# A change to a kernel

A Trainium2 kernel in raw Bass. Each change is traced through the code before it is run; then its result is given, and at the end why.

## The inputs

From the reference program:

~~~python
kernel_name = 'mk_flamingo_gated_d1_seqx_r8_277a4f'
~~~

The reference program's inputs, by name, type and shape:

~~~text
x: float32 [8, 256, 256]
ctx_2048: float32 [8, 64, 256]
g_xattn: float32 [1]
g_ffn: float32 [1]
L0_xattn_ln_w: float32 [256]
L0_xattn_ln_b: float32 [256]
L0_xattn_wq: float32 [2048, 256]
L0_xattn_wq_scale: float32 []
L0_xattn_q_in_scale: float32 [256]
L0_xattn_wqx: float32 [2048, 256]
L0_xattn_wqx_scale: float32 []
L0_xattn_qx_in_scale: float32 [256]
L0_xattn_wk: float32 [1024, 256]
L0_xattn_wk_scale: float32 []
L0_xattn_k_in_scale: float32 [256]
L0_xattn_wv: float32 [1024, 256]
L0_xattn_wv_scale: float32 []
L0_xattn_v_in_scale: float32 [256]
L0_xattn_w_kv_x: float32 [2048, 256]
L0_xattn_qln_w: float32 [128]
L0_xattn_qln_b: float32 [128]
L0_xattn_kln_w: float32 [128]
L0_xattn_kln_b: float32 [128]
L0_xattn_qxln_w: float32 [128]
L0_xattn_qxln_b: float32 [128]
L0_xattn_kxln_w: float32 [128]
L0_xattn_kxln_b: float32 [128]
L0_xattn_wproj: float32 [256, 4096]
L0_xattn_proj_w_scale: float32 []
L0_xattn_proj_in_scale: float32 []
L0_xattn_proj_smooth: float32 [4096]
L0_ffn_gate_w: float32 [8, 256]
L0_ffn_w1: float32 [8, 256, 176]
L0_ffn_w3: float32 [8, 256, 176]
L0_ffn_w2: float32 [8, 176, 256]
L0_ffn_sw1: float32 [256, 352]
L0_ffn_sw3: float32 [256, 352]
L0_ffn_sw2: float32 [352, 256]
~~~

## The kernel

This version passes the check below. Parts that the changes do not touch are left out, as marked.

~~~python
import math
from contextlib import ExitStack
import concourse.bass as bass
from concourse import mybir
F32 = mybir.dt.float32
F16 = mybir.dt.float16
BF16 = mybir.dt.bfloat16
U16 = mybir.dt.uint16
ALU = mybir.AluOpType
ACT = mybir.ActivationFunctionType
AX = mybir.AxisListType
P = 128
B, S, SC, H = 8, 256, 64, 256
G, HPG, D = 8, 2, 128
NH = G * HPG
HC = H // P
ST = S // P
E, I, SHARED = 8, 176, 352
# ... lines 19 to 23 left out
CU = 2
UNITS = FC // CU
STEPS = B * G
# ... lines 27 to 30 left out
NT = B * ST
# ... lines 32 to 35 left out
WSCALE = 256.0
Q8 = 1.0 / 256.0
FP8MAX = 448.0 * Q8
PSCALE, VSCALE = 1024.0, 64.0
RNE7 = 1.5 * 2.0 ** 30
HOLDS = 3
FRONT_G = 2
TAIL_G = 6
WQ, WQX, WK, WKX, WVX, WV, WB = 0, 256, 512, 640, 768, 896, 1024
# ... lines 45 to 50 stand in the diff
def build(nc, x, wallT, wpT, w1T, w3T, w2s, gateT, ctxT, vecs, scal, ident, expert_rows, out):
    ctx = ExitStack()
    with ctx:
        def sb(name, shape, dt):
# ... lines 55 to 62 stand in the diff
        stage = sb("stage", [P, 2, HC, WB], F32)
        vec = sb("vec", [P, NVEC], F32)
        scl = sb("scl", [P, 8], F32)
        idt = sb("idt", [P, P], F32)
        qmap = sb("qmap", [P, 4], F32)
# ... lines 68 to 96 left out
        zf = sb("zf", [P, ST, H], F32)
        lnT = z
# ... lines 99 to 101 left out
        raw = sb("raw", [P, 2, NU, D], F32)
        sq = sb("sq", [P, 2, NU, D], F32)
        ss = sb("ss", [P, 2, NU], F32)
        var = sb("var", [P, 2, NU], F32)
# ... lines 106 to 124 stand in the diff
        assert 3 * WF + EC * P <= HC * G * WB
# ... lines 126 to 131 left out
        UW = CU * P
        UN = HC * UW + HC * UW + CU * H
        fstage = [sq_flat[:, 0:UN], raw_flat[:, 0:UN]]
        q_flat = qT[:, :, :, :, :].rearrange("p a k h s -> p a (k h s)")
# ... lines 136 to 143 stand in the diff
        small = sq_flat[:, UN:UN + 8 * te]
# ... lines 145 to 150 left out
        ld_w = [sem("ld_w0"), sem("ld_w1")]
        ld_ffn = [sem("ld_ffn0"), sem("ld_ffn1")]
        exps_set, tanh_done, consts = sem("exps_set"), sem("tanh_done"), sem("consts")
        w_summed, w_scaled, w_centred, w_hi_done, w_lo_done = (sem("w_" + n) for n in (
            "summed", "scaled", "centred", "hi_done", "lo_done"))
        ctx_hi_done = sem("ctx_hi_done")
# ... lines 157 to 170 stand in the diff
        f_stored = [sem("f_stored0"), sem("f_stored1")]
        def done(eng, s, step):
            if isinstance(step, int) and step < 0:
                return
            eng.wait_ge(s, step + 1)
        def live(step, steps=STEPS):
            return not isinstance(step, int) or 0 <= step < steps
        def tile(buf, i):
# ... lines 179 to 184 stand in the diff
        def unit_parts(u, w1, w3, w2):
# ... lines 186 to 190 left out
            s0, d0 = 2 * HC * UW, u * CU * H
# ... lines 192 to 197 left out
        def _(sp):
            xt = x.rearrange("(t p) h -> p t h", p=P)
            sp.dma_start(xs[:, 0:ST, :], xt[:, 0:ST, :]).then_inc(ld_x0, 16)
# ... lines 201 to 215 stand in the diff
                    dst = fstage[u % 2][:, k * HC * UW:(k + 1) * HC * UW].rearrange("p (c n) -> p c n", c=HC)[:, :, 0:n]
                    sp.dma_start(dst, srcw[:, u * UW:u * UW + n].rearrange("(c p) n -> p c n", p=P)).then_inc(ld_ffn[u % 2], 16)
            def load_down(u):
                for j in range(u * CU, u * CU + CU):
                    rows = min(P, IT - j * P)
# ... lines 221 to 236 stand in the diff
                load_down(u)
# ... lines 238 to 246 left out
        def _(pe):
            def split3(o, lh, ll, rh, rl_, start=True, stop=True):
                nc.tensor.matmul(o, lh, rh, start=start, stop=False)
                nc.tensor.matmul(o, lh, rl_, start=False, stop=False)
                return nc.tensor.matmul(o, ll, rh, start=False, stop=stop)
            def proj(o, kind, rows, col, n):
                for c in range(HC):
                    l = xq[:, kind, c, rows]
# ... lines 255 to 261 stand in the diff
                                                   idt[:, :])
                last.then_inc(s, 1)
            def tick(b, g):
                n0 = b * G + g
                wcol = g * WB
                def par(lag):
                    return (g - lag) % 2
# ... lines 269 to 288 left out
                def project_q(n, t):
                    o, s = (A0, mm_q0) if t == 0 else (A1, mm_q1)
                    if t == 0:
                        done(pe, fr_xq, b)
                        if isinstance(b, int):
                            pe.wait_ge(w_lo_done, g + 1)
# ... lines 295 to 304 stand in the diff
                    last.then_inc(s, 1)
# ... lines 306 to 312 left out
                def project_x(n):
                    done(pe, fr_cx, b)
                    done(pe, a_q1, n)
                    for c in range(HC):
                        wh, wl = (w[:, c, wcol + WKX:wcol + WV] for w in (w_hi, w_lo))
                        ch, cl = (x_[:, c, :, :].rearrange("p a n -> p (a n)") for x_ in (cx_hi, cx_lo))
# ... lines 319 to 379 stand in the diff
                        done(pe, d_x1, b - 2 if g < LAGS else b - 1)
                    for j in range(2 * HPG):
                        for t in range(ST):
                            row = (j // HPG) * NH + og * HPG + j % HPG
                            last = nc.tensor.matmul(JB[:, t * H:(t + 1) * H], cq[:, p, j, t * P:(t + 1) * P], wp[:, row, :],
                                                    start=(og == 0 and j == 0 and t == 0),
                                                    stop=(og == G - 1 and j == 2 * HPG - 1), skip_group_check=True)
# ... lines 387 to 450 stand in the diff
            for g in range(G):
                tick(0, g)
# ... lines 453 to 455 left out
            def logits(t0, t1, bank):
                for t in range(t0, t1):
                    r = slice(t * P, (t + 1) * P)
                    for c in range(HC):
                        last = split3(bank[:, t * E:(t + 1) * E], zT_hi[:, c, r], zT_lo[:, c, r], gate_hi[:, c, :],
                                      gate_lo[:, c, :], start=(c == 0), stop=(c == HC - 1))
                return last
# ... lines 463 to 466 left out
            def ffn_up(blk, j, weights_next=False):
# ... lines 468 to 488 left out
                up((A0, A1)[j % 2], w1_hi, w1_lo).then_inc(f_h, 1)
                done(pe, f_a, m - 2)
                up(A1 if first and j == 0 else (S0, S1)[j % 2], w3_hi, w3_lo, weights_next).then_inc(f_g, 1)
            def ffn_down(m, j, blk=0):
                n = P if j < FC - 1 else FLAST
# ... lines 494 to 504 stand in the diff
                    begin, end = j == 0 and t % 2 == 0, j == FC - 1
# ... lines 506 to 556 left out
        def _(act):
# ... lines 558 to 567 stand in the diff
            def scale(k):
                act.wait_ge(ld_w[k % 2], 16 * (k // 2 + 1))
# ... lines 570 to 582 left out
            def tick(b, g):
                n0 = b * G + g
                def par(lag):
                    return (g - lag) % 2
# ... lines 587 to 603 left out
                def read_x(n, p):
# ... lines 605 to 608 left out
                    nc.scalar.activation(vx_hi[:, g, :], A1[:, D:2 * D], ACT.Copy, scale=VSCALE / WSCALE).then_inc(a_x, 1)
                def key_maps(n, p):
# ... lines 611 to 635 stand in the diff
                    for j in range(HPG * ST):
                        last = nc.scalar.activation(probx[:, p, j, :], S0[:, j * SC:(j + 1) * SC], ACT.Exp,
# ... lines 638 to 677 stand in the diff
                        ffn_tick(0, 3)
# ... lines 679 to 702 stand in the diff
# ... lines 703 to 753 left out
        def _(dve):
# ... lines 755 to 799 left out
            def tail1(tb):
# ... lines 801 to 807 stand in the diff
            def sum_heads(k):
                dve.wait_ge(ld_w[k % 2], 16 * (k // 2 + 1))
# ... lines 810 to 816 left out
            def centre(k, c):
                dve.wait_ge(w_summed, 2 * k + 2)
                for q, (w, m0, n) in enumerate(((WQ, 0, HPG), (WQX, HPG, HPG), (WK, 2 * HPG, 1), (WKX, 2 * HPG + 1, 1))):
                    hd = stage[:, k % 2, c, w:w + n * D].rearrange("p (h d) -> p h d", d=D)
                    mean = msum[:, c, m0:m0 + n].rearrange("p (h o) -> p h o", o=1).to_broadcast([P, n, D])
                    scale = WSCALE if w == WKX else vec[:, C_INS + 2 * q + c:C_INS + 2 * q + c + 1]
# ... lines 823 to 840 left out
            def tick(b, g):
                n0 = b * G + g
                def par(lag):
                    return (g - lag) % 2
                def maxima(n, p, k):
# ... lines 846 to 848 left out
                    if k == 0:
# ... lines 850 to 861 stand in the diff
                    nc.vector.scalar_tensor_tensor(v_lo[:, g, :, :], ov[:, :, 1, :], vscale[:, 0:1], v_hi[:, g, :, :], ALU.mult,
                                                   ALU.subtract).then_inc(d_v, 1)
                def low_vx(n):
                    done(dve, a_x, n)
# ... lines 866 to 875 stand in the diff
                    done(dve, g_u, n - 2)
                    nc.vector.tensor_reduce(ss[:, p, 0:UK], sq[:, p, 0:UK, :], AX.X, ALU.add).then_inc(d_ssq, 1)
# ... lines 878 to 881 left out
                def variances(n, p):
                    done(dve, a_x, n)
                    nc.vector.tensor_reduce(ss[:, p, UK:NU], sq[:, p, UK:NU, :], AX.X, ALU.add).then_inc(d_ss, 1)
                    done(dve, d_ss, n)
                    nc.vector.scalar_tensor_tensor(var[:, p, UK:NU], ss[:, p, UK:NU], 1.0 / D, epsw[:, UK:NU], ALU.mult, ALU.add
                                                   ).then_inc(d_var, 1)
# ... lines 888 to 893 stand in the diff
                    nc.vector.tensor_scalar(cq[:, p, :, :], yb[:, p, :, :], FP8MAX, -FP8MAX, ALU.min, ALU.max).then_inc(d_clip, 1)
                    done(dve, d_clip, n)
                    bits = cq[:, p, :, :].bitcast(U16)
                    nc.vector.tensor_scalar(bits, bits, RNE7, RNE7, ALU.add, ALU.subtract).then_inc(d_rnd, 1)
# ... lines 898 to 900 left out
                tail = live(n0) and live(b - 1, B)
                preps = prep_at.get(g, ()) if isinstance(b, int) and b == 0 else ()
                if isinstance(n0, int) and n0 >= STEPS:
                    if g == 0:
                        for k in range(2): read_q(n0 - 1, par(1), k)
# ... lines 906 to 917 stand in the diff
                        maxima(n0 - 1, par(1), 2)
                        round_out(n0 - 4, par(4))
# ... lines 920 to 932 stand in the diff
# ... lines 933 to 937 left out
                if tail and g == LAGS: residual(b - 1)
# ... lines 939 to 948 stand in the diff
# ... lines 949 to 952 left out
# ... lines 953 to 961 stand in the diff
# ... lines 962 to 968 left out
                    if g == G - 1:
                        done(dve, mm_x, n0)
# ... lines 971 to 977 stand in the diff
            front1(0)
            nc.vector.memset(raw[:, :, UKX, :], 0.0)
# ... lines 980 to 1042 left out
            def best(k_, t0, t1, k):
# ... lines 1044 to 1049 left out
                src = lg[:, r, :] if k == 0 else rest
# ... lines 1051 to 1059 left out
            def weights(k_, t0, t1):
# ... lines 1061 to 1072 left out
                nc.vector.tensor_tensor(cw2[:, r, E:2 * E], w, cwh[:, r, :], ALU.subtract).then_inc(f_cw, 1)
            def ffn_tick(blk, j):
                m = blk * FC + j
                n = P if j < FC - 1 else FLAST
# ... lines 1077 to 1083 stand in the diff
                            last.then_inc(f_out, 1)
# ... lines 1085 to 1131 left out
        def _(pool):
# ... lines 1133 to 1147 left out
            def tail(tb):
# ... lines 1149 to 1151 left out
            def prepare(k):
                pool.wait_ge(w_hi_done, k + 1)
                w = slice(k * WB, (k + 1) * WB)
                nc.gpsimd.tensor_tensor(w_lo[:, :, w], stage[:, k % 2, :, :], w_hi[:, :, w], ALU.subtract).then_inc(w_lo_done, 1)
            def tick(b, g):
                n0 = b * G + g
                def par(lag):
# ... lines 1159 to 1169 stand in the diff
                    done(pool, s_var, n)
                    rsqrt(rstd[:, p, u], var[:, p, u], w).then_inc(s_rstd, 1)
                    done(pool, s_rstd, n)
                    nc.gpsimd.tensor_tensor(raw[:, p, u, :], raw[:, p, u, :],
                                            rstd[:, p, u].rearrange("p (u o) -> p u o", o=1).to_broadcast([P, w, D]),
                                            ALU.mult).then_inc(s_done, 1)
# ... lines 1176 to 1181 stand in the diff
                if g == 1 and live(n0): front(b + 1, 1)
                for k in preps[-1:]:
                    prepare(k)
                if live(n0):
                    if g == 0: front(b + 1, 0)
                    if g == LAGS and live(b - 1, B): tail(b - 1)
# ... lines 1188 to 1200 left out
            def ffn_tick(blk, j):
                m = blk * FC + j
                n = P if j < FC - 1 else FLAST
# ... lines 1204 to 1211 stand in the diff
                ffn_tick(0, j)
# ... lines 1213 to 1219 left out
def kernel(**inputs):
# ... lines 1221 to 1242 left out
    arrays = {
# ... lines 1244 to 1246 left out
        "w2s": np.concatenate([ffn("sw2")[:C0 * P], ffn("w2").reshape(E * I, H), ffn("sw2")[C0 * P:]], axis=0),
        "gateT": ffn("gate_w").T, "ctxT": a["ctx_2048"].reshape(B * SC, H).T, "vecs": vecs, "scal": scal,
# ... lines 1249 to 1255 stand in the diff
    r = run_bass_kernel_spmd(nc, [arrays], core_ids=[0])
    return r.results[0]["out"].reshape(B, S, H)
~~~

## The check

Each version is built for the chip and then run in the instruction-level simulator with its race detector on. The run must end, and the outputs must be finite and agree with the reference within bounds. A version can fail by a data race, a semaphore race, a deadlock, NaN or inf, wrong values, a read of memory that it has not written, or a refusal by the build. The simulator fills memory that was never written with NaN and refuses most reads of bytes that still belong to an earlier tile.

## Change 1, to the kernel above

~~~diff
--- before.py
+++ after.py
@@ -45,6 +45,10 @@
 NORM = 6
 UQ, UK, UKX, NU = 0, ST * 2 * HPG, ST * 2 * HPG + ST, ST * 2 * HPG + ST + 1
 KT = S + SC
+PJ = HPG * ST
+PSELF = ST * PJ * P
+PCOLS = 2 * PSELF + 2 * PJ * SC
+PX0 = 2 * PSELF // P
 C_LNW, C_LNB, C_INS, C_QW, C_KW, C_QXW, C_KXW, C_SM = 0, 2, 4, 12, 14, 16, 18, 20
 NVEC = C_SM + 2 * NH
 S_WQ, S_WQX, S_WK, S_WV, S_PIN, S_PW, S_GX, S_GF = range(8)
@@ -55,8 +59,8 @@
             return ctx.enter_context(nc.sbuf_tensor(name, shape, dt))
         def sem(name):
             return ctx.enter_context(nc.semaphore(name))
-        A0, A1, T0, T1, S0, S1, VB, JB = (ctx.enter_context(nc.psum_tensor(n, [P, 512], F32))
-                                          for n in ("A0", "A1", "T0", "T1", "S0", "S1", "VB", "JB"))
+        A0, A1, T0, XB, S0, S1, VB, JB = (ctx.enter_context(nc.psum_tensor(n, [P, 512], F32))
+                                          for n in ("A0", "A1", "T0", "XB", "S0", "S1", "VB", "JB"))
         w_hi = sb("w_hi", [P, HC, G * WB], F16)
         w_lo = sb("w_lo", [P, HC, G * WB], F16)
         wp = sb("wp", [P, 2 * NH, H], F16)
@@ -106,19 +110,20 @@
         rstd = sb("rstd", [P, 2, NU], F32)
         qT = sb("qT", [P, 2, 2, HPG, S], F32)
         kT = sb("kT", [P, 2, KT], F32)
-        prob = sb("prob", [P, 2, HPG * ST, S], F32)
+        prob = sb("prob", [P, 2, ST, HPG * ST, P], F32)
         probx = sb("probx", [P, 2, HPG * ST, SC], F32)
         nmx = sb("nmx", [P, 2, 8], F32)
         lsum = sb("lsum", [P, 2, 8], F32)
         rl = sb("rl", [P, 2, 8], F32)
-        pT = sb("pT", [P, 2, 5, HPG * S], F16)
+        psrc = sb("psrc", [P, 2, PCOLS], F16)
+        pT = sb("pT", [P, 2, PCOLS // P, P], F16)
         v_hi = sb("v_hi", [P, G, ST, D], F16)
         v_lo = sb("v_lo", [P, G, ST, D], F16)
         vx_hi = sb("vx_hi", [P, G, D], F16)
         vx_lo = sb("vx_lo", [P, G, D], F16)
         yb = sb("yb", [P, 2, 2 * HPG, S], BF16)
         cq = yb[:, :, :, :].bitcast(F16)
-        ctx_f = prob[:, 0, :, :].rearrange("p a s -> p (a s)").rearrange("p (c n) -> p c n", c=HC)
+        ctx_f = prob[:, 0, :, :, :].rearrange("p k j s -> p (k j s)").rearrange("p (c n) -> p c n", c=HC)
         zT_hi, zT_lo = (stage[:, k, :, :].rearrange("p c n -> p (c n)").bitcast(F16).rearrange("p (c n) -> p c n", c=HC)
                         for k in range(2))
         WF = HC * FC * P
@@ -136,8 +141,7 @@
         act_s = q_flat[:, 0, :].rearrange("p (k n) -> p k n", k=2)
         act_a = q_flat[:, 1, :].rearrange("p (k n) -> p k n", k=2)
         act_b = zq[:, :, :, :].rearrange("p k c s -> p (k c s)").bitcast(F32).rearrange("p (k n) -> p k n", k=2)
-        a_hi = pT[:, 0, 0:3, :]
-        a_lo = pT[:, 1, 0:3, :]
+        a_hi, a_lo = (pT[:, k, 0:12, :].rearrange("p (k a) s -> p k (a s)", k=3) for k in range(2))
         yout = v_lo[:, :, :, :].rearrange("p g t d -> p (g t d)").bitcast(F32)[:, 0:BT * H].rearrange("p (t h) -> p t h", h=H)
         cwT = v_hi[:, :, :, :].rearrange("p g t d -> p (g t d)")[0:2 * E, 0:NT * P]
         te = NT * E
@@ -157,14 +161,15 @@
         fr_st, fr_var, fr_rs, fr_sub, fr_z1, fr_z2, fr_T, fr_ln, fr_y, fr_q, fr_xq, fr_cx = (sem("fr_" + n) for n in (
             "st", "var", "rs", "sub", "z1", "z2", "T", "ln", "y", "q", "xq", "cx"))
         ta_st, ta_var, ta_rs, ta_sub, ta_z, ta_T, ta_hi, ta_lo = (sem("ta_" + n) for n in ("st", "var", "rs", "sub", "z", "T", "hi", "lo"))
-        mm_q0, mm_q1, mm_kv, mm_x, mm_qT, mm_qxT, mm_kT, mm_s0, mm_s1, mm_sx, mm_p0, mm_p1, mm_px, mm_core, mm_xo_half, \
-            mm_xo, mm_out = (sem("mm_" + n) for n in "q0 q1 kv x qT qxT kT s0 s1 sx p0 p1 px core xo_half xo out".split())
-        a_q0, a_q1, a_kv, a_x, a_kT, a_e0, a_e1, a_ex, a_p0, a_p1, a_px, a_core, a_xo = (
-            sem("a_" + n) for n in "q0 q1 kv x kT e0 e1 ex p0 p1 px core xo".split())
-        d_v, d_vx, d_ss, d_var, d_qT, d_qxT, d_m0, d_m1, d_mx, d_rl, d_p0, d_p1, d_px, d_clip, d_rnd, d_cq, d_x1 = (
-            sem("d_" + n) for n in "v vx ss var qT qxT m0 m1 mx rl p0 p1 px clip rnd cq x1".split())
-        d_ssq, d_varq = sem("d_ssq"), sem("d_varq")
-        g_rstdq, g_uq, g_rstd, g_u, g_norm = (sem("g_" + n) for n in "rstdq uq rstd u norm".split())
+        mm_q0, mm_q1, mm_kv, mm_x, mm_qT, mm_qxT, mm_kT, mm_s0, mm_s1, mm_sx, mm_core, mm_xo, mm_out = (
+            sem("mm_" + n) for n in "q0 q1 kv x qT qxT kT s0 s1 sx core xo out".split())
+        ld_pT = sem("ld_pT")
+        a_q0, a_q1, a_kv, a_x, a_kT, a_e0, a_e1, a_ex, a_ph, a_core, a_xo = (
+            sem("a_" + n) for n in "q0 q1 kv x kT e0 e1 ex ph core xo".split())
+        d_v, d_vx, d_ss, d_var, d_qT, d_qxT, d_m0, d_m1, d_mx, d_rl, d_clip, d_rnd, d_cq, d_x1 = (
+            sem("d_" + n) for n in "v vx ss var qT qxT m0 m1 mx rl clip rnd cq x1".split())
+        d_ssq, d_varq, d_ls = sem("d_ssq"), sem("d_varq"), sem("d_ls")
+        g_rstdq, g_uq, g_rstd, g_u, g_norm, g_pl = (sem("g_" + n) for n in "rstdq uq rstd u norm pl".split())
         f_whi, f_wlo, f_lgm, f_lgr, f_lg, f_rt, f_ex, f_cwm, f_cw, f_cwT, f_cwTs, f_h, f_g, f_bc, f_silu, f_a, f_b, f_ahi, \
             f_alo, f_y, f_out = (sem("f_" + n) for n in (
                 "whi wlo lgm lgr lg rt ex cwm cw cwT cwTs h g bc silu a b ahi alo y out").split())
@@ -179,6 +184,8 @@
             return buf[:, i, :] if isinstance(i, int) else buf[:, bass.ds(i, 1), :].rearrange("p a h -> p (a h)")
         def cols(buf, start, n):
             return buf[:, :, start:start + n] if isinstance(start, int) else buf[:, :, bass.ds(start, n)]
+        def pair(p):
+            return psrc[:, p, 2 * PSELF:].rearrange("p (j k c) -> p j k c", k=2, c=SC)
         prep_at = {0: (1, 2)} | {g: (g + 2,) for g in range(1, G - 2)}
         def routed(j):
             return C0 <= j < C0 + EC
@@ -201,15 +208,25 @@
             sp.dma_start(vec[:, :], vecs).then_inc(ld_vec, 16)
             sp.dma_start(scl[:, :], scal.to_broadcast([P, 8])).then_inc(ld_vec, 16)
             sp.dma_start(idt[:, :], ident).then_inc(ld_vec, 16)
-            for k in range(G):
+            def load_stage(k):
+                if k >= 2:
+                    sp.wait_ge(w_lo_done, k - 1)
+                sp.dma_start(stage[:, k % 2, :, :], wallT[:, k * WB:(k + 1) * WB].rearrange("(c p) n -> p c n", p=P)
+                             ).then_inc(ld_w[k % 2], 16)
+            def flip(n, p):
+                done(sp, g_pl, n)
+                done(sp, mm_xo, n - 2)
+                sp.dma_start_transpose(pT[:, p, :, :], psrc[:, p, :]).then_inc(ld_pT, 16)
+            for k in range(G - 1):
                 if k == 2:
                     sp.dma_start(ctx_f, ctxT.rearrange("(c p) n -> p c n", p=P)).then_inc(ld_ctx, 16)
                     sp.dma_start(gate_f[:, :, :], gateT.rearrange("(c p) e -> p c e", p=P)).then_inc(ld_ctx, 16)
                     sp.dma_start(xs[:, ST:B * ST, :], xt[:, ST:B * ST, :]).then_inc(ld_x, 16)
-                if k >= 2:
-                    sp.wait_ge(w_lo_done, k - 1)
-                sp.dma_start(stage[:, k % 2, :, :], wallT[:, k * WB:(k + 1) * WB].rearrange("(c p) n -> p c n", p=P)
-                             ).then_inc(ld_w[k % 2], 16)
+                load_stage(k)
+            flip(0, 0)
+            load_stage(G - 1)
+            for n in range(1, STEPS - G):
+                flip(n, n % 2)
             def load_up(u):
                 n = min(UW, IT - u * UW)
                 for k, srcw in enumerate((w1T, w3T)):
@@ -221,16 +238,22 @@
                     c0 = 2 * HC * UW + (j % CU) * H
                     sp.dma_start(fstage[u % 2][0:rows, c0:c0 + H], w2s[j * P:j * P + rows, :]).then_inc(ld_ffn[u % 2], 16)
             assert 2 * HC * UW <= NU * D
+            for n in range(STEPS - G, STEPS - 4):
+                flip(n, n % 2)
             sp.wait_ge(d_ss, STEPS - 1)
             load_up(0)
+            flip(STEPS - 4, 0)
             sp.wait_ge(mm_kT, STEPS - 1)
             load_up(1)
             sp.wait_ge(mm_x, STEPS)
             sp.dma_start(sel, expert_rows).then_inc(ld_rows, 16)
             sp.wait_ge(d_ss, STEPS)
             load_down(0)
+            flip(STEPS - 3, 1)
             sp.wait_ge(mm_kT, STEPS)
             load_down(1)
+            flip(STEPS - 2, 0)
+            flip(STEPS - 1, 1)
             for u in range(2, UNITS):
                 sp.wait_ge(f_wlo, u - 1)
                 load_up(u)
@@ -255,7 +278,7 @@
                     nc.tensor.matmul(o, l, w_hi[:, c, col:col + n], start=(c == 0), stop=False)
                     last = nc.tensor.matmul(o, l, w_lo[:, c, col:col + n], start=False, stop=(c == HC - 1))
                 return last
-            def transpose_tokens(src, s, bank=A1):
+            def transpose_tokens(src, s, bank=XB):
                 for c in range(HC):
                     for t in range(ST):
                         last = nc.tensor.transpose(bank[:, c * S + t * P:c * S + (t + 1) * P], src[:, t, c * P:(c + 1) * P],
@@ -295,10 +318,6 @@
                         done(pe, d_v, n - 1)
                     else:
                         done(pe, d_vx, n - 1)
-                        if g == FRONT_G + 1:
-                            done(pe, fr_ln, b + 1)
-                        if g == TAIL_G + 1:
-                            done(pe, ta_lo, b - 1)
                     r = slice(t * P, (t + 1) * P)
                     for k, w in enumerate((WQ, WQX)):
                         last = proj(o[:, k * HPG * D:(k + 1) * HPG * D], k, r, wcol + w, HPG * D)
@@ -319,61 +338,36 @@
                         last = split3(A1[:, 0:2 * D], ch, cl, wh, wl, start=(c == 0), stop=(c == HC - 1))
                     last.then_inc(mm_x, 1)
                 def transpose_q(n, p, k):
-                    o, s = (T1, mm_qT) if k == 0 else (T0, mm_qxT)
                     if k == 0:
                         done(pe, g_uq, n)
-                        done(pe, d_p1, n - 3)
+                        done(pe, a_kT, n - 1)
                     else:
-                        done(pe, d_px, n - 3)
+                        done(pe, d_qT, n)
                     for h in range(HPG):
                         for t in range(ST):
-                            last = nc.tensor.transpose(o[:, h * S + t * P:h * S + (t + 1) * P],
+                            last = nc.tensor.transpose(T0[:, h * S + t * P:h * S + (t + 1) * P],
                                                        raw[:, p, UQ + t * 2 * HPG + k * HPG + h, :], idt[:, :])
-                    last.then_inc(s, 1)
+                    last.then_inc((mm_qT, mm_qxT)[k], 1)
                 def transpose_k(n, p):
                     done(pe, g_u, n)
-                    done(pe, d_qT, n)
+                    done(pe, d_qxT, n)
                     for t in range(ST):
-                        nc.tensor.transpose(T1[:, t * P:(t + 1) * P], raw[:, p, UK + t, :], idt[:, :])
-                    nc.tensor.transpose(T1[:, S:KT], raw[0:SC, p, UKX, :], idt[0:SC, 0:SC]).then_inc(mm_kT, 1)
-                def transpose_p(n, p, k):
-                    o, s = (T0, mm_p0) if k == 0 else (T1, mm_p1)
-                    if k == 0:
-                        done(pe, g_norm, n)
-                        if live(n + 2):
-                            done(pe, d_qxT, n + 2)
-                        else:
-                            done(pe, d_px, n - 1)
-                    elif live(n + 2):
-                        done(pe, a_kT, n + 2)
-                    else:
-                        done(pe, d_p1, n - 1)
-                    for j in range(HPG * ST):
-                        last = nc.tensor.transpose(o[:, j * P:(j + 1) * P], prob[:, p, j, k * P:(k + 1) * P], idt[:, :])
-                    last.then_inc(s, 1)
-                def transpose_px(n, p):
-                    done(pe, d_p0, n)
-                    for h in range(HPG):
-                        both = probx[:, p, h * ST:(h + 1) * ST, :].rearrange("p t c -> p (t c)")
-                        last = nc.tensor.transpose(T0[:, h * P:(h + 1) * P], both, idt[:, :])
-                    last.then_inc(mm_px, 1)
+                        nc.tensor.transpose(T0[:, t * P:(t + 1) * P], raw[:, p, UK + t, :], idt[:, :])
+                    nc.tensor.transpose(T0[:, S:KT], raw[0:SC, p, UKX, :], idt[0:SC, 0:SC]).then_inc(mm_kT, 1)
                 def pv_core(n, p, vg):
-                    done(pe, d_p0, n); done(pe, d_p1, n)
-                    done(pe, a_xo, n - 1)
+                    pe.wait_ge(ld_pT, (n + 1) * 16)
+                    done(pe, a_core, n - 1)
                     for t in range(ST):
-                        last = split3(VB[:, :], v_hi[:, vg, t, :], v_lo[:, vg, t, :], pT[:, p, t, :], pT[:, p, ST + t, :],
+                        hi, lo = (pT[:, p, k * 2 * PJ + t * PJ:k * 2 * PJ + (t + 1) * PJ, :].rearrange("p j s -> p (j s)")
+                                  for k in range(2))
+                        last = split3(VB[:, :], v_hi[:, vg, t, :], v_lo[:, vg, t, :], hi, lo,
                                       start=(t == 0), stop=(t == ST - 1))
                     last.then_inc(mm_core, 1)
-                def pv_cross(n, p, vg, t):
-                    if t == 0:
-                        done(pe, d_px, n)
-                        done(pe, a_core, n)
-                    else:
-                        done(pe, mm_xo_half, n)
-                    r = slice(t * SC, (t + 1) * SC)
-                    o = VB[:, :].rearrange("p (h t s) -> p h t s", h=HPG, t=ST)[:, :, t, :]
-                    hi, lo = (pT[r, p, 4, i * HPG * P:(i + 1) * HPG * P] for i in range(2))
-                    split3(o, vx_hi[r, vg, :], vx_lo[r, vg, :], hi, lo).then_inc((mm_xo_half, mm_xo)[t], 1)
+                def pv_cross(n, p, vg):
+                    done(pe, a_xo, n - 1)
+                    both = pT[:, p, PX0:PX0 + PJ, :].rearrange("p j s -> p (j s)")
+                    nc.tensor.matmul(XB[:, :], vx_hi[:, vg, :], both, start=True, stop=False)
+                    nc.tensor.matmul(XB[:, :], vx_lo[0:SC, vg, :], both[0:SC], start=False, stop=True).then_inc(mm_xo, 1)
                 def project_out(n, p, og):
                     done(pe, d_cq, n)
                     if og == 0:
@@ -387,64 +381,55 @@
                     last.then_inc(mm_out, 1)
                 if isinstance(n0, int) and n0 >= STEPS:
                     if g == 0:
-                        pv_cross(n0 - 5, par(5), (g - 5) % G, 1)
+                        transpose_q(n0 - 1, par(1), 0)
                         done(pe, ta_lo, B - 2)
                         done(pe, d_v, STEPS - 1)
-                        logits(0, 5, A0)
-                        for k in range(2): transpose_q(n0 - 1, par(1), k)
+                        logits(0, 7, A0)
+                        transpose_q(n0 - 1, par(1), 1)
+                        logits(7, NT - ST, A0).then_inc(f_lgm, 1)
                         scores_cross(n0 - 2, par(2))
-                        logits(5, NT - ST, A0).then_inc(f_lgm, 1)
-                        transpose_p(n0 - 3, par(3), 0)
                         transpose_k(n0 - 1, par(1))
                         pv_core(n0 - 4, par(4), (g - 4) % G)
-                        transpose_p(n0 - 3, par(3), 1)
-                        transpose_px(n0 - 3, par(3))
+                        pv_cross(n0 - 4, par(4), (g - 4) % G)
                         for h in range(HPG): scores_self(n0 - 1, par(1), h)
                         project_out(n0 - 5, par(5), (g - 5) % G)
-                        for t in range(ST): pv_cross(n0 - 4, par(4), (g - 4) % G, t)
                         scores_cross(n0 - 1, par(1))
                         ffn_up(0, 0)
                         return
-                    if g == 1: transpose_p(n0 - 3, par(3), 0)
-                    if g == 2: transpose_px(n0 - 3, par(3))
-                    if live(n0 - 4): pv_core(n0 - 4, par(4), (g - 4) % G)
-                    if g == 1:
-                        transpose_p(n0 - 3, par(3), 1)
-                        transpose_px(n0 - 3, par(3))
+                    if live(n0 - 4):
+                        pv_core(n0 - 4, par(4), (g - 4) % G)
+                        pv_cross(n0 - 4, par(4), (g - 4) % G)
                     project_out(n0 - 5, par(5), (g - 5) % G)
-                    if live(n0 - 4):
-                        for t in range(ST): pv_cross(n0 - 4, par(4), (g - 4) % G, t)
-                    if g == 1:
-                        for k in range(2): transpose_p(n0 - 2, par(2), k)
                     if g <= C0 + 1: ffn_up(0, g)
                     return
                 if live(n0): project_q(n0, 0)
-                if live(n0 - 5): pv_cross(n0 - 5, par(5), (g - 5) % G, 1)
                 if live(n0 - 1): transpose_q(n0 - 1, par(1), 0)
+                if g == FRONT_G and live(n0):
+                    done(pe, fr_z2, b + 1)
+                    done(pe, a_xo, n0 - 5)
+                    transpose_tokens(z, fr_T)
+                if g == TAIL_G and live(n0) and live(b - 1, B):
+                    done(pe, ta_z, b - 1)
+                    done(pe, a_xo, n0 - 5)
+                    transpose_tokens(zf, ta_T)
+                if live(n0): project_q(n0, 1)
                 if live(n0 - 1): transpose_q(n0 - 1, par(1), 1)
-                if live(n0): project_q(n0, 1)
                 if live(n0): project_kv(n0)
-                if live(n0 - 3): transpose_p(n0 - 3, par(3), 0)
+                if live(n0 - 4): pv_core(n0 - 4, par(4), (g - 4) % G)
                 if live(n0): project_x(n0)
                 if live(n0 - 1): transpose_k(n0 - 1, par(1))
                 if live(n0 - 2): scores_cross(n0 - 2, par(2))
-                if live(n0 - 4): pv_core(n0 - 4, par(4), (g - 4) % G)
-                if live(n0 - 3): transpose_p(n0 - 3, par(3), 1)
-                if live(n0 - 3): transpose_px(n0 - 3, par(3))
-                if g == FRONT_G and live(n0):
-                    done(pe, d_vx, n0)
-                    done(pe, fr_z2, b + 1)
-                    transpose_tokens(z, fr_T)
-                if g == TAIL_G and live(n0) and live(b - 1, B):
-                    done(pe, d_vx, n0)
-                    done(pe, ta_z, b - 1)
-                    transpose_tokens(zf, ta_T)
+                if live(n0 - 4):
+                    if g == FRONT_G:
+                        done(pe, fr_ln, b + 1)
+                    if g == TAIL_G and live(b - 1, B):
+                        done(pe, ta_lo, b - 1)
+                    pv_cross(n0 - 4, par(4), (g - 4) % G)
                 for h in range(HPG):
                     if live(n0 - 1): scores_self(n0 - 1, par(1), h)
                 if isinstance(n0, int) and n0 == LAGS:
                     pe.wait_ge(ld_wp, 16)
                 if live(n0 - LAGS): project_out(n0 - LAGS, par(LAGS), (g - LAGS) % G)
-                if live(n0 - 4): pv_cross(n0 - 4, par(4), (g - 4) % G, 0)
             pe.wait_ge(ld_vec, 48)
             done(pe, fr_z2, 0)
             transpose_tokens(z, fr_T)
@@ -494,11 +479,11 @@
                 done(pe, f_alo, m)
                 if j == 0:
                     if isinstance(m, int) and m == 0:
-                        done(pe, d_p1, STEPS - 1); done(pe, d_px, STEPS - 1)
+                        done(pe, a_kT, STEPS - 1); done(pe, a_xo, STEPS - 1)
                     else:
                         done(pe, f_out, blk * 2 - 1)
                 for t in range(BT):
-                    o = (T0, T1)[t // 2][:, (t % 2) * H:(t % 2 + 1) * H]
+                    o = (T0, XB)[t // 2][:, (t % 2) * H:(t % 2 + 1) * H]
                     r = slice(t * P, (t + 1) * P)
                     wh, wl = w2_hi[0:n, j * H:(j + 1) * H], w2_lo[0:n, j * H:(j + 1) * H]
                     ah, al = a_hi[0:n, j % 3, r], a_lo[0:n, j % 3, r]
@@ -558,10 +543,10 @@
             def front_ln(fb):
                 done(act, fr_T, fb)
                 for c in range(HC):
-                    last = nc.scalar.activation(lnT[:, c, :], A1[:, c * S:(c + 1) * S], ACT.Identity,
+                    last = nc.scalar.activation(lnT[:, c, :], XB[:, c * S:(c + 1) * S], ACT.Identity,
                                                 bias=vec[:, C_LNB + c:C_LNB + c + 1], scale=vec[:, C_LNW + c:C_LNW + c + 1])
                 last.then_inc(fr_ln, 1)
-            def tail_high(tb, bank=A1):
+            def tail_high(tb, bank=XB):
                 done(act, ta_T, tb)
                 nc.scalar.activation(cols(zT_hi, tb * S, S), bank[:, :].rearrange("p (c s) -> p c s", c=HC), ACT.Copy
                                      ).then_inc(ta_hi, 1)
@@ -611,25 +596,23 @@
                     done(act, mm_kT, n)
                     done(act, mm_sx, n - 2)
                     for k, w in ((slice(0, S), C_KW), (slice(S, KT), C_KXW)):
-                        last = nc.scalar.activation(kT[:, p, k], T1[:, k], ACT.Identity, bias=vec[:, w + 1:w + 2],
+                        last = nc.scalar.activation(kT[:, p, k], T0[:, k], ACT.Identity, bias=vec[:, w + 1:w + 2],
                                                     scale=vec[:, w:w + 1])
                     last.then_inc(a_kT, 1)
-                def high_p(n, p, k):
-                    o, s, r = ((T0, mm_p0, a_p0), (T1, mm_p1, a_p1), (T0, mm_px, a_px))[k]
-                    done(act, s, n)
-                    done(act, mm_xo if k == 2 else mm_core, n - 2)
-                    n_ = HPG * P if k == 2 else HPG * S
-                    nc.scalar.activation(pT[:, p, 4 if k == 2 else k, 0:n_], o[:, 0:n_], ACT.Copy, scale=PSCALE).then_inc(r, 1)
+                def high_p(n, p):
+                    done(act, g_norm, n)
+                    act.wait_ge(ld_pT, (n - 1) * 16) if not isinstance(n, int) or n >= 2 else None
+                    nc.scalar.activation(psrc[:, p, 0:PSELF], prob[:, p, :, :, :].rearrange("p k j s -> p (k j s)"), ACT.Copy)
+                    nc.scalar.activation(pair(p)[:, :, 0, :], probx[:, p, :, :], ACT.Copy).then_inc(a_ph, 1)
                 def exp_self(n, p, h):
                     o, s, r = (S1, d_m0, a_e0) if h == 0 else (S0, d_m1, a_e1)
                     done(act, s, n)
                     if h == 0:
-                        done(act, d_rl, n - 2)
-                        done(act, mm_px, n - 2)
+                        done(act, g_pl, n - 2)
                     for t in range(ST):
                         j = h * ST + t
-                        last = nc.scalar.activation(prob[:, p, j, :], o[:, t * S:(t + 1) * S], ACT.Exp, bias=nmx[:, p, j:j + 1],
-                                                    accum_out=lsum[:, p, j:j + 1])
+                        last = nc.scalar.activation(prob[:, p, :, j, :], o[:, t * S:(t + 1) * S].rearrange("p (k s) -> p k s", s=P),
+                                                    ACT.Exp, bias=nmx[:, p, j:j + 1], accum_out=lsum[:, p, j:j + 1])
                     last.then_inc(r, 1)
                 def exp_cross(n, p):
                     done(act, d_mx, n)
@@ -638,40 +621,33 @@
                                                     bias=nmx[:, p, 4 + j:5 + j], accum_out=lsum[:, p, 4 + j:5 + j])
                     last.then_inc(a_ex, 1)
                 def scale_out(n, p, k, og):
-                    s, r = ((mm_core, a_core), (mm_xo, a_xo))[k]
+                    o, s, r = ((VB, mm_core, a_core), (XB, mm_xo, a_xo))[k]
                     done(act, s, n)
                     if k == 0:
                         done(act, mm_out, n - 2)
                     for h in range(HPG):
                         col = k * NH + og * HPG + h
-                        last = nc.scalar.activation(yb[:, p, k * HPG + h, :], VB[:, h * S:(h + 1) * S], ACT.Copy,
+                        last = nc.scalar.activation(yb[:, p, k * HPG + h, :], o[:, h * S:(h + 1) * S], ACT.Copy,
                                                     scale=rsm[:, col:col + 1])
                     last.then_inc(r, 1)
                 if isinstance(n0, int) and n0 >= STEPS:
                     if g == 0:
-                        scale_out(n0 - 5, par(5), 1, (g - 5) % G)
                         ffn_high(0)
+                        high_p(n0 - 3, par(3))
+                        key_maps(n0 - 1, par(1))
                         exp_cross(n0 - 2, par(2))
-                        high_p(n0 - 3, par(3), 0)
-                        key_maps(n0 - 1, par(1))
-                        scale_out(n0 - 4, par(4), 0, (g - 4) % G)
-                        for k in (2, 1): high_p(n0 - 3, par(3), k)
+                        for k in range(2): scale_out(n0 - 4, par(4), k, (g - 4) % G)
                         for h in range(HPG): exp_self(n0 - 1, par(1), h)
-                        scale_out(n0 - 4, par(4), 1, (g - 4) % G)
+                        high_p(n0 - 2, par(2))
                         exp_cross(n0 - 1, par(1))
                         ffn_tick(0, 0)
                     if g == 1:
-                        high_p(n0 - 3, par(3), 0)
-                        scale_out(n0 - 4, par(4), 0, (g - 4) % G)
-                        for k in (2, 1): high_p(n0 - 3, par(3), k)
+                        for k in range(2): scale_out(n0 - 4, par(4), k, (g - 4) % G)
                         ffn_high(1)
-                        scale_out(n0 - 4, par(4), 1, (g - 4) % G)
-                        for k in range(2): high_p(n0 - 2, par(2), k)
+                        high_p(n0 - 2, par(2))
                     if g == 2:
-                        high_p(n0 - 3, par(3), 2)
-                        scale_out(n0 - 4, par(4), 0, (g - 4) % G)
+                        for k in range(2): scale_out(n0 - 4, par(4), k, (g - 4) % G)
                         ffn_tick(0, 1)
-                        scale_out(n0 - 4, par(4), 1, (g - 4) % G)
                     if g == 3:
                         ffn_tick(0, 2)
                         for k in range(2): scale_out(n0 - 4, par(4), k, (g - 4) % G)
@@ -679,24 +655,22 @@
                     return
                 preps = prep_at.get(g, ()) if isinstance(b, int) and b == 0 else ()
                 if live(n0): read_q(n0, par(0), 0)
-                if live(n0 - 5): scale_out(n0 - 5, par(5), 1, (g - 5) % G)
+                if live(n0 - 3): high_p(n0 - 3, par(3))
+                if g == FRONT_G and live(n0):
+                    front_ln(b + 1)
+                if g == TAIL_G and live(n0) and live(b - 1, B):
+                    tail_high(b - 1)
                 if live(n0): read_q(n0, par(0), 1)
                 for k in preps[:-1]:
                     high(k)
                 for k in preps[-1:]:
                     scale(k)
                 if live(n0): read_kv(n0, par(0))
-                if live(n0 - 3): high_p(n0 - 3, par(3), 0)
+                if live(n0 - 4): scale_out(n0 - 4, par(4), 0, (g - 4) % G)
                 if live(n0): read_x(n0, par(0))
                 if live(n0 - 1): key_maps(n0 - 1, par(1))
                 if live(n0 - 2): exp_cross(n0 - 2, par(2))
-                if live(n0 - 4): scale_out(n0 - 4, par(4), 0, (g - 4) % G)
-                if live(n0 - 3): high_p(n0 - 3, par(3), 2)
-                if live(n0 - 3): high_p(n0 - 3, par(3), 1)
-                if g == FRONT_G and live(n0):
-                    front_ln(b + 1)
-                if g == TAIL_G and live(n0) and live(b - 1, B):
-                    tail_high(b - 1)
+                if live(n0 - 4): scale_out(n0 - 4, par(4), 1, (g - 4) % G)
                 for k in preps[-1:]:
                     high(k)
                 for h in range(HPG):
@@ -801,7 +775,7 @@
                 done(dve, d_x1, tb)
                 hold()
                 statistics(lambda t: tile(xs, tb * ST + t), bst2, mv2, ve2, tb * 2, ta_st, ta_var)
-            def tail_low(tb, bank=A1):
+            def tail_low(tb, bank=XB):
                 done(dve, ta_hi, tb)
                 nc.vector.tensor_tensor(cols(zT_lo, tb * S, S), bank[:, :].rearrange("p (c s) -> p c s", c=HC),
                                         cols(zT_hi, tb * S, S), ALU.subtract).then_inc(ta_lo, 1)
@@ -850,12 +824,6 @@
                         done(dve, a_ex, n - 2)
                     nc.vector.tensor_reduce(nmx[:, p, j:j + rows], o[:, 0:rows * w].rearrange("p (r w) -> p r w", w=w), AX.X,
                                             ALU.max, negate=True).then_inc(r, 1)
-                def low_p(n, p, k):
-                    o, s, r = ((T0, a_p0, d_p0), (T1, a_p1, d_p1), (T0, a_px, d_px))[k]
-                    n_ = HPG * P if k == 2 else HPG * S
-                    hi, lo = (pT[:, p, 4, 0:n_], pT[:, p, 4, n_:2 * n_]) if k == 2 else (pT[:, p, k, :], pT[:, p, ST + k, :])
-                    done(dve, s, n)
-                    nc.vector.scalar_tensor_tensor(lo, o[:, 0:n_], PSCALE, hi, ALU.mult, ALU.subtract).then_inc(r, 1)
                 def low_v(n):
                     done(dve, a_kv, n)
                     ov = A0[:, :].rearrange("p (t k d) -> p t k d", k=2, d=D)
@@ -866,10 +834,10 @@
                     nc.vector.scalar_tensor_tensor(vx_lo[:, g, :], A1[:, D:2 * D], VSCALE / WSCALE, vx_hi[:, g, :], ALU.mult,
                                                    ALU.subtract).then_inc(d_vx, 1)
                 def read_q(n, p, k):
-                    o, s, r = (T1, mm_qT, d_qT) if k == 0 else (T0, mm_qxT, d_qxT)
+                    s, r = (mm_qT, d_qT) if k == 0 else (mm_qxT, d_qxT)
                     done(dve, s, n)
                     done(dve, mm_s1 if k == 0 else mm_sx, n - 2)
-                    nc.vector.tensor_scalar(qT[:, p, k, :, :].rearrange("p h s -> p (h s)"), o[:, :], qmap[:, 2 * k:2 * k + 1],
+                    nc.vector.tensor_scalar(qT[:, p, k, :, :].rearrange("p h s -> p (h s)"), T0[:, :], qmap[:, 2 * k:2 * k + 1],
                                             qmap[:, 2 * k + 1:2 * k + 2], ALU.mult, ALU.add).then_inc(r, 1)
                 def squares_q(n, p):
                     done(dve, a_q1, n)
@@ -888,6 +856,8 @@
                 def sums(n, p):
                     done(dve, a_ex, n)
                     done(dve, g_norm, n - 2)
+                    nc.vector.tensor_scalar(lsum[:, p, :], lsum[:, p, :], 1.0 / PSCALE, None, ALU.mult).then_inc(d_ls, 1)
+                    done(dve, d_ls, n)
                     nc.vector.reciprocal(rl[:, p, :], lsum[:, p, :]).then_inc(d_rl, 1)
                 def round_out(n, p):
                     done(dve, a_xo, n)
@@ -906,12 +876,9 @@
                         maxima(n0 - 2, par(2), 2)
                         ffn_low(0)
                         sums(n0 - 2, par(2))
-                        low_p(n0 - 3, par(3), 0)
                         read_logits(0, 0, NT - ST, A0)
                         round_out(n0 - 5, par(5))
-                        low_p(n0 - 3, par(3), 2)
                         maxima(n0 - 1, par(1), 0)
-                        low_p(n0 - 3, par(3), 1)
                         maxima(n0 - 1, par(1), 1)
                         done(dve, mm_kT, STEPS - 1)
                         best(0, 0, NT - ST, 0)
@@ -920,13 +887,10 @@
                         sums(n0 - 1, par(1))
                     if g == 1:
                         ffn_tick(0, 0)
-                        for k in (0, 2, 1): low_p(n0 - 3, par(3), k)
                         best(0, 0, NT - ST, 1)
-                        for k in range(2): low_p(n0 - 2, par(2), k)
                         ffn_low(1)
                         round_out(n0 - 4, par(4))
                     if g == 2:
-                        low_p(n0 - 3, par(3), 2)
                         ffn_tick(0, 1)
                         round_out(n0 - 4, par(4))
                         weights(0, 0, NT - ST)
@@ -939,10 +903,10 @@
                 if live(n0 - 1): read_q(n0 - 1, par(1), 0)
                 if preps and n0 > 0: sum_heads(preps[-1])
                 if live(n0 - 1): read_q(n0 - 1, par(1), 1)
+                if tail and g == TAIL_G: tail_low(b - 1)
                 if live(n0): squares_q(n0, par(0))
                 if live(n0): low_v(n0)
                 if live(n0): variances_q(n0, par(0))
-                if live(n0 - 3): low_p(n0 - 3, par(3), 0)
                 if live(n0): low_vx(n0)
                 if live(n0 - 2): maxima(n0 - 2, par(2), 2)
                 if live(n0): variances(n0, par(0))
@@ -953,9 +917,7 @@
                 if between and g == G - 1:
                     done(dve, mm_kv, n0)
                     front_xq(b + 1)
-                if live(n0 - 3): low_p(n0 - 3, par(3), 2)
                 if live(n0 - 1): maxima(n0 - 1, par(1), 0)
-                if live(n0 - 3): low_p(n0 - 3, par(3), 1)
                 if live(n0 - 1): maxima(n0 - 1, par(1), 1)
                 if between:
                     if isinstance(n0, int) and n0 == 0:
@@ -971,7 +933,6 @@
                         front_cx(b + 1)
                 if tail:
                     if g == LAGS: tail1(b - 1)
-                    if g == TAIL_G: tail_low(b - 1)
             nc.vector.memset(euler[:, :], math.e)
             nc.vector.memset(mhalf[:, :], -0.5).then_inc(exps_set, 1)
             dve.wait_ge(ld_x0, 16)
@@ -1077,7 +1038,7 @@
                 def finish(ob):
                     done(dve, f_y, ob * FC + FC - 1)
                     for t in range(BT):
-                        o = (T0, T1)[t // 2][:, (t % 2) * H:(t % 2 + 1) * H]
+                        o = (T0, XB)[t // 2][:, (t % 2) * H:(t % 2 + 1) * H]
                         last = nc.vector.scalar_tensor_tensor(yout[:, t, :], o, gates[:, 3:4], tile(xs, ob * BT + t),
                                                               ALU.mult, ALU.add)
                         if t % (BT // 2) == BT // 2 - 1:
@@ -1159,11 +1120,19 @@
                     return (g - lag) % 2
                 def normalise_p(n, p):
                     done(pool, d_rl, n)
-                    for buf, c0, w in ((prob, 0, S), (probx, 4, SC)):
-                        last = nc.gpsimd.tensor_tensor(
-                            buf[:, p, :, :], buf[:, p, :, :],
-                            rl[:, p, c0:c0 + 4].rearrange("p (j o) -> p j o", o=1).to_broadcast([P, 4, w]), ALU.mult)
-                    last.then_inc(g_norm, 1)
+                    nc.gpsimd.tensor_tensor(
+                        prob[:, p, :, :, :], prob[:, p, :, :, :],
+                        rl[:, p, 0:PJ].rearrange("p (o j i) -> p o j i", o=1, i=1).to_broadcast([P, ST, PJ, P]), ALU.mult)
+                    nc.gpsimd.tensor_tensor(
+                        probx[:, p, :, :], probx[:, p, :, :],
+                        rl[:, p, PJ:2 * PJ].rearrange("p (j o) -> p j o", o=1).to_broadcast([P, PJ, SC]), ALU.mult
+                        ).then_inc(g_norm, 1)
+                def low_p(n, p):
+                    done(pool, a_ph, n)
+                    nc.gpsimd.tensor_tensor(psrc[:, p, PSELF:2 * PSELF], prob[:, p, :, :, :].rearrange("p k j s -> p (k j s)"),
+                                            psrc[:, p, 0:PSELF], ALU.subtract)
+                    nc.gpsimd.tensor_tensor(pair(p)[:, :, 1, :], probx[:, p, :, :], pair(p)[:, :, 0, :], ALU.subtract
+                                            ).then_inc(g_pl, 1)
                 def normalise_u(n, p, keys):
                     u, s_var, s_rstd, s_done = (slice(UK, NU), d_var, g_rstd, g_u) if keys else (slice(0, UK), d_varq, g_rstdq, g_uq)
                     w = u.stop - u.start
@@ -1176,6 +1145,7 @@
                 preps = prep_at.get(g, ()) if isinstance(b, int) and b == 0 else ()
                 for k in preps[:-1]:
                     prepare(k)
+                if live(n0 - 3): low_p(n0 - 3, par(3))
                 if live(n0):
                     for keys in (False, True): normalise_u(n0, par(0), keys)
                 if live(n0 - 2): normalise_p(n0 - 2, par(2))
@@ -1204,8 +1174,8 @@
                 done(pool, f_ahi, m)
                 nc.gpsimd.tensor_tensor(a_lo[0:n, j % 3, :], act_b[0:n, j % 2, :], a_hi[0:n, j % 3, :], ALU.subtract
                                         ).then_inc(f_alo, 1)
-            tick(B, 0)
-            tick(B, 1)
+            for g in range(3):
+                tick(B, g)
             exps(0, 0, NT - ST)
             done(pool, mm_core, STEPS - 1)
             for j in range(FC):
@@ -1249,7 +1219,7 @@
         "ident": np.eye(P, dtype=np.float32), "expert_rows": rows,
     }
     arrays = {k: np.ascontiguousarray(v) for k, v in arrays.items()}
-    nc = bacc.Bacc("TRN2", target_bir_lowering=False, num_devices=1)
+    nc = bacc.Bacc("TRN2", target_bir_lowering=False, num_devices=1, dynamic_dma_scratch_size=8192)
     args = [nc.dram_tensor(k, v.shape, mb.dt.from_np(v.dtype), kind="ExternalInput").ap() for k, v in arrays.items()]
     out = nc.dram_tensor("out", (B * S, H), mb.dt.float32, kind="ExternalOutput").ap()
     build(nc, *args, out)
~~~

### Trace

**Step 1, hunks in order.**
- Constants: PJ = 4, PSELF = 2·4·128 = 1024, PCOLS = 2048 + 512 = 2560, PX0 = 16.
- Bank T1 becomes XB.
- `prob` becomes [key half, j, 128]; `psrc` is new (fp16); `pT` is now 20 blocks of 128.
- `ctx_f`, `a_hi` and `a_lo` are re-viewed.
- Semaphores: the p0/p1/px families go; `ld_pT`, `a_ph`, `g_pl` and `d_ls` arrive.
- SP: `load_stage`, and `flip(n, p)`, a DMA transpose of psrc into pT, run for n = 0..63 among the loads.
- PE: token transposes move to XB, q/k transposes go through T0, the p transposes go, `pv_cross` becomes one group in XB, and ticks are reordered.
- ACT: `high_p` reads SBUF, `scale_out` reads VB or XB, and `front_ln`/`tail_high` move earlier.
- DVE: `low_p` leaves, `sums` gains a scaling, `tail_low` moves earlier.
- FFN down and finish: T1 becomes XB.
- Pool: `normalise_p` is re-viewed, `low_p` is added, and there are three drain ticks.
- Host: scratch is set to 8192.

**Step 2, layout.** Does the transposed layout match the matmuls? `psrc` holds hi as (k, j, s), then lo, then pairs (j, k, c). Block 8·hl + 4·t + j of pT therefore has the keys of half t on partitions and queries along the row. `pv_core` takes `k * 2 * PJ + t * PJ`, that is blocks 0..3, 4..7 for hi and 8..11, 12..15 for lo: a match. Columns (j s), with j = h·ST + t, equal h·256 + t·128 + s, which `scale_out` reads as `o[:, h * S:(h + 1) * S]`. Cross blocks 16..19 hold hi on partitions 0-63 and lo on 64-127. `vx_hi[:, vg, :]` over 128 rows gives vx_hi·(hi+lo), provided both halves hold the same 64 context rows. `project_x` merges `"p a n -> p (a n)"`, and the old code used one 64-row half per query tile, so they do. `vx_lo[0:SC]` then adds vx_lo·hi. The arithmetic holds.

**Step 3, scale.** `lsum` is multiplied by 1/1024 before the reciprocal, so normalised p carries PSCALE exactly where the old copy applied it. The in-place write is followed by `done(dve, d_ls, n)`, so the reciprocal does not read it stale. `exp_self(n+2)` rewrites that parity only after `g_pl` n.

**Step 4, bank T0.** transpose_q k=0 waits `a_kT` n-1; k=1 waits `d_qT`; transpose_k waits `d_qxT`. Each reader is finished before the next writer starts, so the PSUM collision rule is met.

**Step 5, bank XB.** `transpose_tokens` waits `a_xo` n0-5, covering the previous tick's `pv_cross`. At g = 2, `pv_cross` waits `fr_ln` b+1; at g = 6 it waits `ta_lo` b-1. At n0 = 2 `pv_cross` is not live. The first one, at n0 = 4, follows `ld_pT`, hence `a_ph` 0, which ACT issues in tick 3 after `front_ln` of tick 2. FFN down waits `a_xo` 63 and `a_kT` 63. Closed.

**Step 6, deadlock at the start.** SP issues load_stage(6) once w_lo_done ≥ 5, then flip(0), then load_stage(7). flip(0) needs `g_pl` 0, from Pool's low_p(0) in tick 3, which needs high_p(0) and normalise_p(0) of tick 2. Weight 7 is first used by the preparation in tick 5. Nothing before flip(0) needs load 7. No cycle.

**Step 7, the drain.** Pool runs low_p(61), (62), (63) in its three ticks. ACT's order is high_p(61), exp_self(63) (needs `g_pl` 61), high_p(62), then high_p(63) in g = 1 after scale_out(61), which needs flip(61). flip(61) stands behind d_ss ≥ 64, reached in tick 63. flip(62) stands behind mm_kT ≥ 64, which PE gives before pv_core(60). No cycle there either. `a_hi` reuses pT[:, 0]; ffn_tick(0, 1) on ACT comes after scale_out(62), hence after pv_core(62). The body of ffn_tick is left out.

**Step 8, ld_pT.** Every flip does `.then_inc(ld_pT, 16)` on one semaphore. The waits are `pe.wait_ge(ld_pT, (n + 1) * 16)` and, in high_p, `act.wait_ge(ld_pT, (n - 1) * 16)`. Can two flips be in flight at once? flip(n+1) waits only `g_pl` n+1 and `mm_xo` n-1.

Trace n = 0. flip(1) needs `g_pl` 1, from low_p(1) after high_p(1). high_p(1) skips the ld_pT wait, since `n >= 2` is false; its other input is `g_norm` 1. `mm_xo` -1 is skipped. Between flips SP has only load_stage(7), which waits w_lo_done ≥ 6. None of these waits on completion of flip(0). So flip(0) and flip(1) may both be outstanding while pv_core(0) waits for 16.

Middle trip, n = 20: flip(21) needs high_p(21), which waits ld_pT ≥ 320, meaning flips 0..19. It also needs mm_xo(19), whose pv_core waited for 320. flip(20) is named in neither. ACT reaches high_p(21) in tick 24 after read_q(24), and PE does project_q(24, 0) before pv_core(20), so no hidden path through flip(20) appears. Last trip: flip(63) needs high_p(63), which waits 992 (flips 0..61), and mm_xo 61; flip(62) is not covered.

**Step 9, does the queue order them?** Both flips issue from SP. The Trainium skill's DMA page states that completion is not FIFO per issuing engine. It says that a DMA counts to 16 through engines that finish independently, and that two in-flight DMAs sharing one semaphore let a wait pass before the earlier has landed; it asks for one semaphore per in-flight slot. The wait for 16(n+1) can thus be met partly by flip(n+1)'s increments while part of flip(n) is missing. high_p's wait has the same defect, with flip(n-2) and flip(n-1). By contrast `ld_w` and `ld_ffn` are split by parity.

**Step 10, the rest.** Transpose dtype is fp16, source rows number 128, destination is SBUF, and the issuer is SP: the page's constraints hold. All transposes belong to one SP stream. Growth is psrc 10,240 B, with pT unchanged at 10,240 B; the halved scratch returns space, and the total cannot be formed from the printed lines. `pair(p)` and the broadcast `rl` have at most three free dimensions. On Pool, low_p waits `a_ph`, which follows `g_norm`.

**Step 11, weighing.** Values, banks and progress hold as traced. The one fault is the single `ld_pT`, whose intermediate counts can be met by different transposes; it is present from flips 0 and 1 onward. The forecast is a semaphore race, with the remaining doubt that the detector may take transposes of one queue as ordered.

Verdict before the run: it fails with a semaphore race (chance of passing: 30 in 100).

### Result

The version failed with a semaphore race.

~~~text
SemaphoreRace: SP (I-76) increments semaphore 152:ld_pT from 16 to 32 and is not ordered after PE (I-654)'s wait for it >= 16, which can be met by SP (I-72) (incremented it to 16) and also by this update: on hardware the wait may pass after either.
~~~

## Trying a fix

Steps 8 and 9 found it. In the message, SP (I-76) is flip(1), raising `ld_pT` from 16 to 32; SP (I-72) is flip(0); PE (I-654) waits for 16 in pv_core(0). The wait in `high_p` shares the slip, so both need per-parity counts.

~~~diff
--- before.py
+++ after.py
@@ -164,5 +164,5 @@
         mm_q0, mm_q1, mm_kv, mm_x, mm_qT, mm_qxT, mm_kT, mm_s0, mm_s1, mm_sx, mm_core, mm_xo, mm_out = (
             sem("mm_" + n) for n in "q0 q1 kv x qT qxT kT s0 s1 sx core xo out".split())
-        ld_pT = sem("ld_pT")
+        ld_pT = [sem("ld_pT0"), sem("ld_pT1")]
         a_q0, a_q1, a_kv, a_x, a_kT, a_e0, a_e1, a_ex, a_ph, a_core, a_xo = (
             sem("a_" + n) for n in "q0 q1 kv x kT e0 e1 ex ph core xo".split())
@@ -217,5 +217,5 @@
                 done(sp, g_pl, n)
                 done(sp, mm_xo, n - 2)
-                sp.dma_start_transpose(pT[:, p, :, :], psrc[:, p, :]).then_inc(ld_pT, 16)
+                sp.dma_start_transpose(pT[:, p, :, :], psrc[:, p, :]).then_inc(ld_pT[p], 16)
             for k in range(G - 1):
                 if k == 2:
@@ -356,5 +356,5 @@
                     nc.tensor.transpose(T0[:, S:KT], raw[0:SC, p, UKX, :], idt[0:SC, 0:SC]).then_inc(mm_kT, 1)
                 def pv_core(n, p, vg):
-                    pe.wait_ge(ld_pT, (n + 1) * 16)
+                    pe.wait_ge(ld_pT[p], (n - p + 2) * 8)
                     done(pe, a_core, n - 1)
                     for t in range(ST):
@@ -602,5 +602,5 @@
                 def high_p(n, p):
                     done(act, g_norm, n)
-                    act.wait_ge(ld_pT, (n - 1) * 16) if not isinstance(n, int) or n >= 2 else None
+                    act.wait_ge(ld_pT[p], (n - p) * 8) if not isinstance(n, int) or n >= 2 else None
                     nc.scalar.activation(psrc[:, p, 0:PSELF], prob[:, p, :, :, :].rearrange("p k j s -> p (k j s)"), ACT.Copy)
                     nc.scalar.activation(pair(p)[:, :, 0, :], probx[:, p, :, :], ACT.Copy).then_inc(a_ph, 1)
~~~

Per parity, flip n brings the count to 8(n - p + 2). flip(n+2) waits for `mm_xo` n, which follows pv_core(n)'s wait; it also follows high_p(n+2), which waits for flip n. So each later increment on a semaphore comes after the waits it could disturb. One more semaphore is needed, while the change removed many. The counts stay linear in a symbolic n. A fault hidden behind this early stop remains the main risk. Chance of passing: 77 in 100.

The patched version passed the check.

The run confirms that the two per-parity semaphores in `ld_pT` pass the check; the patched version was not run on a chip. The patch cures the fault: flips n and n+1 may still overlap, and nothing of the change is given up beyond one more semaphore. Waiting in `flip` for the previous transpose would also mend it, at the cost of that overlap. The new wait in `high_p` was not tested alone, so its need is not proven by a run.

## Why change 1 failed

A wait for at least a count is safe from an uncounted increment that is ordered after the wait, or after the increments it counted; here neither held. Before the change PE did these transposes, and `pv_core` waited on `d_p0` and `d_p1`, raised by one in-order engine.

A chip would be at risk too (not run): the Trainium skill's DMA page reports stale data on trn2 when two in-flight DMAs shared a semaphore.

The trace in hindsight. The forecast was right. Steps 8 and 9 decided it, and both hold. The counts recompute: `high_p(21)` and `pv_core(19)` both wait for 320, and `high_p(63)` for 992, flips 0..61. The result settles step 11's doubt about transposes of one queue: the checker does not take them as ordered. Step 7 named a left-out `ffn_tick` body. Step 2 inferred that both context halves hold the same rows; their fill is not printed. Step 9's second instance, the wait in `high_p`, is gone in the patched version, which waits on `ld_pT[p]` for `(n - p) * 8`.

To carry over. For each wait for at least a count, look at every increment of that semaphore that the wait does not count. The wait is safe from such an increment if it is ordered after the wait or after the increments that the wait counts. Where neither holds, as for DMAs in flight together on one semaphore, give each in-flight slot its own semaphore and count, or make the later DMA wait for the earlier one.
